# A change to a kernel

A Trainium2 kernel in Tile for eight cores. Each change is traced through the code before it is run; then its result is given, and at the end why.

## The inputs

From the reference program:

~~~python
kernel_name = 'mk_vit_tower_d1_tok_img1024_r4_7aa954'
~~~

The reference program's inputs, by name, type and shape, before any split over the cores:

~~~text
x: bfloat16 [64, 96, 96, 3]
L0_tok_W: bfloat16 [768, 256]
L0_attn_latent_w: bfloat16 [256, 72]
L0_attn_latent_b: bfloat16 [72]
L0_attn_Wd_w: bfloat16 [16, 256, 72]
L0_attn_Wd_b: bfloat16 [16, 72]
L0_attn_out_w: bfloat16 [1152, 256]
L0_attn_out_b: bfloat16 [256]
L0_ffn_w_gate: bfloat16 [1024, 256]
L0_ffn_w_up: bfloat16 [1024, 256]
L0_ffn_w_down: bfloat16 [256, 1024]
~~~

## The kernel

This version passes the check below.

~~~python
from contextlib import ExitStack
import ml_dtypes
import numpy as np
import concourse.bass as bass
from concourse import mybir
BF = mybir.dt.bfloat16
F16 = mybir.dt.float16
F32 = mybir.dt.float32
ALU = mybir.AluOpType
ACT = mybir.ActivationFunctionType
AX = mybir.AxisListType
T = 36
H, L, C, I = 16, 72, 256, 1024
CH = [(0, 3), (3, 3), (6, 2)]
MAGIC = 1536.0
GSC = 2.0 ** -10
EIGHT = ("core_a", "core_b", "hbm")
def input_shard_spec():
    return {
        "x": (EIGHT, None, None, None),
        "L0_ffn_w_gate": (EIGHT, None),
        "L0_ffn_w_up": (EIGHT, None),
        "L0_ffn_w_down": (None, EIGHT),
    }
def _const_np():
    m = np.zeros((128, 128 + 14 * T), np.float32)
    m[:, :128] = np.eye(128)
    mk = m[:, 128:].reshape(128, 14, T)
    s = np.arange(T)
    for p in range(128):
        for g in range(12):
            mk[p, g] = np.where(s <= 8 * (g % 4) + p // 16, 0.0, -1e30)
        for g in (12, 13):
            mk[p, g] = np.where(s <= 32 + (p % 64) // 16, 0.0, -1e30)
    return m.astype(ml_dtypes.bfloat16)
class Sched:
    LAT = {"PE": 200, "V": 170, "S": 170, "G": 170}
    WARM = 5100
    def __init__(self, engines, psum, fill):
        self.fill = fill
        self.engines = engines
        self.psum = psum
        self.ops = []
        self.chunk = 0
    def op(self, eng, cost, fn, r=(), w=(), alloc=None, at=0, lat=0, chunk=None):
        self.ops.append(dict(eng=eng, cost=cost, fn=fn, r=list(r), w=list(w), alloc=alloc, at=at, lat=lat, chunk=self.chunk if chunk is None else chunk, i=len(self.ops)))
    @staticmethod
    def cost(op, e):
        n, k = op["cost"] if isinstance(op["cost"], tuple) else (op["cost"], 1)
        if e == "PE":
            return n / 1.95
        if e == "V":
            return 70 + n / 0.96 / k
        if e == "S":
            return 70 + n / 1.2
        return 100 + n / 0.9
    def prepare(self):
        ops = self.ops
        writers, users = {}, {}
        for o in ops:
            o["deps"] = set()
            for k in o["r"]:
                assert k in writers, (k, o["i"])
                o["deps"].update(writers[k])
                users.setdefault(k, []).append(o["i"])
            for k in o["w"]:
                writers.setdefault(k, []).append(o["i"])
                users.setdefault(k, []).append(o["i"])
            o["deps"].discard(o["i"])
            o["c"] = {e: self.cost(o, e) for e in (("V", "S") if o["eng"] == "VS" else (o["eng"],))}
        self.users = users
        self.succ = succ = {o["i"]: [] for o in ops}
        for o in ops:
            for d in o["deps"]:
                succ[d].append(o["i"])
        self.tail = tail = {}
        for o in reversed(ops):
            e = min(o["c"], key=o["c"].get)
            tail[o["i"]] = o["c"][e] + self.LAT[e] + o["lat"] + max((tail[s] for s in succ[o["i"]]), default=0)
        banks = {o["alloc"][1] for o in ops if o["alloc"]}
        for o in ops:
            o["banks"] = [k for k in o["r"] if k in banks and o["eng"] != "PE"]
    def plan(self, prio, near=200):
        ops, users = self.ops, self.users
        held = {}
        free = {e: 0.0 for e in self.LAT}
        free["PE"] = 600.0
        done, out = {}, []
        slots = {t: [None] * n for t, n in self.psum.items()}
        turn = {t: 0 for t in self.psum}
        need = {o["i"]: len(o["deps"]) for o in ops}
        ready = {o["i"]: o["at"] for o in ops if not o["deps"]}
        while ready:
            cand = []
            for i, rd in ready.items():
                o = ops[i]
                if o["alloc"]:
                    tag = o["alloc"][0]
                    sl = slots[tag]
                    prev = sl[turn[tag] % len(sl)]
                    if prev is not None:
                        us = users[prev]
                        if any(u not in done for u in us):
                            continue
                        rd = max(rd, max(done[u] for u in us))
                for k in o["banks"]:
                    if k in held:
                        rd = max(rd, held[k] + 100)
                for e, c in o["c"].items():
                    st = rd if rd > free[e] else free[e]
                    if e == "PE" and st < self.WARM:
                        c *= 1.63
                    cand.append((st, st + c, prio[i], i, e))
            assert cand, "stuck"
            first = min(cand)[0] + near
            best = max((c for c in cand if c[0] <= first), key=lambda c: (c[2], -c[1], -c[3]))
            st, en, _, i, e = min((c for c in cand if c[3] == best[3]), key=lambda c: c[1])
            o = ops[i]
            if o["alloc"]:
                tag, key = o["alloc"]
                slots[tag][turn[tag] % len(slots[tag])] = key
                turn[tag] += 1
            for k in o["banks"]:
                held[k] = en
            free[e] = en
            done[i] = en + self.LAT[e] + o["lat"]
            out.append((st, en, i, e))
            del ready[i]
            for s in self.succ[i]:
                need[s] -= 1
                if not need[s]:
                    ready[s] = max([ops[s]["at"]] + [done[d] for d in ops[s]["deps"]])
        assert len(out) == len(ops), "stuck"
        return max(done.values()), out
    def default(self, bonus=8000):
        return [self.tail[o["i"]] + bonus * (2 - o["chunk"]) for o in self.ops]
    def emit(self, order):
        last = 600.0
        for st, en, i, e in order:
            if e == "PE":
                if last < self.WARM:
                    self.fill(int((min(st, self.WARM) - last) * 0.95 / 214))
                gap = st - max(last, self.WARM)
                if gap > 250:
                    self.fill(int((gap - 100) * 0.55 / 131))
                last = en
            self.ops[i]["fn"](self.engines[e])
def kernel(tc, ins, outs):
    nc = tc.nc
    x = ins["x"]
    out = outs[0]
    V, S, G, PE = nc.vector, nc.scalar, nc.gpsimd, nc.tensor
    with ExitStack() as ctx:
        big = ctx.enter_context(tc.sbuf_pool(name="big", bufs=1))
        p_tr = ctx.enter_context(tc.psum_pool(name="p_tr", bufs=2))
        p_g = ctx.enter_context(tc.psum_pool(name="p_g", bufs=4))
        p_w = ctx.enter_context(tc.psum_pool(name="p_w", bufs=1))
        p_s = ctx.enter_context(tc.psum_pool(name="p_s", bufs=1))
        ctx.enter_context(tc.manual_schedule())
        def sb(shape, dt, name):
            return big.tile(shape, dt, name=name)
        cidm = sb([128, 128 + 14 * T], BF, "cidm")
        idt = nc.inline_tensor(_const_np(), name="const_c")
        wsh = sb([128, 3, 256], BF, "wsh")
        bl = sb([32, L], BF, "bl")
        xs = sb([128, 3, 592], BF, "xs")
        wt = sb([128, 8, C], BF, "wt")
        lw = sb([128, 2, L], BF, "lw")
        wd = sb([128, H, 2, L], BF, "wd")
        obr = sb([128, C], BF, "obr")
        ow = sb([128, H, C], BF, "ow")
        zz = sb([128, 256], BF, "zz")
        xv = x.rearrange("b h w c -> (b h) (w c)").rearrange("(t p two) f -> p t (two f)", p=128, two=2)
        wv = ins["L0_tok_W"].rearrange("(p2 two qc) h -> two qc p2 h", two=2, qc=48)
        sync = nc.sync
        nc.scalar.preload_act_table_set("natural_log_exp_and_others")
        sync.dma_start(out=xs[:, 0, 0:576], in_=xv[:, 0])
        sync.dma_start(out=cidm[:, 0:128], in_=idt[:, 0:128])
        V.memset(zz[:], 0.0)
        V.memset(wt[32:64], 0.0)
        G.memset(wt[96:128], 0.0)
        V.memset(xs[:, :, 576:592], 0.0)
        V.memset(bl[:], 0.0)
        V.memset(obr[:], 0.0)
        V.memset(ow[64:128], 0.0)
        sync.dma_start(out=xs[:, 1, 0:576], in_=xv[:, 1])
        sync.dma_start(out=wt[0:48], in_=wv[0])
        sync.dma_start(out=wt[64:112], in_=wv[1])
        sync.dma_start(out=wsh[:, 0], in_=ins["L0_ffn_w_gate"][:, :])
        sync.dma_start(out=wsh[:, 1], in_=ins["L0_ffn_w_up"][:, :])
        sync.dma_start(out=wsh[:, 2].rearrange("p (k i) -> p k i", k=2), in_=ins["L0_ffn_w_down"].rearrange("(k p) i -> p k i", k=2))
        sync.dma_start(out=lw[:], in_=ins["L0_attn_latent_w"].rearrange("(p k) l -> p k l", k=2))
        sync.dma_start(out=xs[:, 2, 0:576], in_=xv[:, 2])
        for q in range(2):
            sync.dma_start(out=wd[:, 8 * q:8 * q + 8].rearrange("p h k l -> p h (k l)"),
                           in_=ins["L0_attn_Wd_w"][8 * q:8 * q + 8].rearrange("h (p k) l -> p h (k l)", k=2))
        sync.dma_start(out=bl[0:16], in_=ins["L0_attn_Wd_b"][:, :])
        sync.dma_start(out=bl[16:17], in_=ins["L0_attn_latent_b"].rearrange("(o l) -> o l", o=1))
        sync.dma_start(out=cidm[:, 128:], in_=idt[:, 128:])
        nc.sync.dma_start(out=ow[:L], in_=ins["L0_attn_out_w"].rearrange("(h l) c -> l h c", h=H))
        sync.dma_start(out=obr[0:1, :], in_=ins["L0_attn_out_b"].rearrange("(o l) -> o l", o=1))
        ident = cidm[:, 0:128]
        mask = cidm[:, 128:]
        identh = sb([128, 128], F16, "identh")
        onesf = sb([128, 128], F32, "onesf")
        e0 = sb([128, 128], BF, "e0")
        epsb = sb([128, 1], F32, "epsb")
        magb = sb([128, 1], F32, "magb")
        G.memset(epsb[:], 1e-5)
        G.memset(magb[:], -MAGIC)
        lne = sb([128, 1], F32, "lne")
        G.memset(lne[:], float(np.log(1e-5)))
        zTs = [sb([128, H, n * T], BF, f"zT{c}") for c, (i0, n) in enumerate(CH)]
        G.memset(onesf[:], 1.0)
        G.memset(e0[:], 0.0)
        G.memset(e0[0:1, :], 1.0)
        kvB, Ps = [], []
        for c, (i0, n) in enumerate(CH):
            kvB.append(sb([L, n, 192], BF, f"kvB{c}"))
            G.memset(kvB[c][:], 0.0)
        for c, (i0, n) in enumerate(CH):
            Ps.append(sb([128, 14 if n == 3 else 10, 64], BF, f"P{c}"))
            G.memset(Ps[c][:], 0.0)
        spare = p_w.tile([128, 512], F32, name="w")
        def fill(n):
            for i in range(n):
                PE.matmul(spare[:, 0:256], lhsT=zz[:, 0:128], rhs=zz[:], start=True, stop=True)
        sc = Sched({"PE": PE, "V": V, "S": S, "G": G}, {"tr": 2, "g": 4, "s": 1}, fill)
        op = sc.op
        pool = {"tr": p_tr, "g": p_g, "s": p_s}
        env = {}
        def copy(e, dst, src):
            if e is S:
                S.copy(dst, src)
            else:
                V.tensor_copy(dst, src)
        op("V", (128, 4), lambda e: V.tensor_copy(identh[:], ident), r=[], w=["identh"], at=3000)
        for c, (i0, n) in enumerate(CH):
            op("G", 1400, lambda e, c=c: G.memset(zTs[c][64:128], 0.0), w=[f"zT_{c}"], at=[6500, 8500, 12000][c])
        bT = sb([L, 8, H], BF, "bT")
        lbc = sb([L, 1], F32, "lbc")
        def f(e):
            env["pb"] = p_tr.tile([128, 1024], BF, name="tr")
            PE.transpose(env["pb"][:L, 0:32], bl[:], ident[:32, :32])
        op("PE", 64, f, w=["pb"], alloc=("tr", "pb"), at=10500)
        def f(e):
            V.tensor_copy(bT[:], env["pb"][:L, 0:16].unsqueeze(1).to_broadcast([L, 8, H]))
            V.tensor_copy(lbc[:], env["pb"][:L, 16:17])
        op("V", 220, f, r=["pb"], w=["bT", "lbc"])
        asum = sb([128, 3], F32, "asum")
        asums = sb([128, 8, 3], F32, "asums")
        op("V", 768, lambda e: V.tensor_reduce(out=asum[:], in_=wsh[:], axis=AX.X, op=ALU.add, apply_absolute_value=True), w=["asum"], at=5900, chunk=1)
        def f(e):
            with tc.collective(replica_groups=[list(range(8))], shared_outs=[asums[:]], sems=1) as cc:
                inc = cc.remote_dma_broadcast_einops(asums[:], asum[:], remote_sem=cc.sems[0], repeat="R p f -> S p R f")
                cc.wait_inc(cc.sems[0], inc, acquire=[asums[:]])
        op("G", 100, f, r=["asum"], w=["asums"], lat=3500)
        def f(e):
            env["pw"] = p_g.tile([128, 512], F32, name="g")
            PE.matmul(env["pw"][:, 0:24], lhsT=onesf[:], rhs=asums[:].rearrange("p r f -> p (r f)"), start=True, stop=True)
        op("PE", 256, f, r=["asums"], w=["pw"], alloc=("g", "pw"))
        mw = sb([128, 3], F32, "mw")
        rw = sb([128, 3], F32, "rw")
        K0 = sb([128, 1], F32, "K0")
        cdn = sb([128, 1], F32, "cdn")
        tq = sb([128, 3, 256], F16, "tq")
        tq2 = sb([128, 3, 256], F16, "tq2")
        tern = sb([128, 3, 256], BF, "tern")
        terns = sb([128, 8, 3, 256], BF, "terns")
        def f(e):
            V.tensor_reduce(out=mw[:], in_=env["pw"][:, 0:24].rearrange("p (r f) -> p f r", f=3), axis=AX.X, op=ALU.add)
            V.tensor_scalar(out=mw[:], in0=mw[:], scalar1=1.0 / (I * C), scalar2=1e-5, op0=ALU.mult, op1=ALU.max)
            V.reciprocal(rw[:], mw[:])
        op("V", 400, f, r=["pw"], w=["mw"], chunk=1)
        def f(e):
            for i in range(3):
                G.tensor_scalar(out=tq[:, i], in0=wsh[:, i], scalar1=rw[:, i:i + 1], scalar2=MAGIC, op0=ALU.mult, op1=ALU.add)
        op("G", 1200, f, r=["mw"], w=["tq"])
        op("V", (768, 4), lambda e: V.tensor_scalar(out=tq2[:], in0=tq[:], scalar1=MAGIC + 1.0, scalar2=MAGIC - 1.0, op0=ALU.min, op1=ALU.max), r=["tq"], w=["tq2"], chunk=1)
        def f(e):
            G.tensor_tensor(out=K0[:], in0=mw[:, 0:1], in1=mw[:, 0:1], op=ALU.mult)
            G.tensor_tensor(out=K0[:], in0=K0[:], in1=mw[:, 1:2], op=ALU.mult)
            G.tensor_scalar(out=K0[:], in0=K0[:], scalar1=2.0 ** 30 / 127.0 ** 3, scalar2=0.0, op0=ALU.mult, op1=ALU.add)
            G.tensor_scalar(out=cdn[:], in0=mw[:, 2:3], scalar1=1.0, scalar2=0.0, op0=ALU.mult, op1=ALU.add)
        op("G", 600, f, r=["mw"], w=["K0"])
        def f(e):
            env["ptw"] = p_tr.tile([128, 1024], F16, name="tr")
            for i in range(3):
                for k in range(2):
                    PE.transpose(env["ptw"][:, (2 * i + k) * 128:(2 * i + k + 1) * 128], tq2[:, i, 128 * k:128 * k + 128], identh[:])
        op("PE", 800, f, r=["tq2", "identh"], w=["ptw"], alloc=("tr", "ptw"))
        def f(e):
            d, s_ = tern[:].rearrange("p a b -> p (a b)"), env["ptw"][:, 0:768]
            if e is S:
                S.activation(d, s_, ACT.Identity, bias=magb[:])
            else:
                V.tensor_scalar(out=d, in0=s_, scalar1=-MAGIC, scalar2=None, op0=ALU.add)
        op("VS", 768, f, r=["ptw"], w=["tern"])
        def f(e):
            with tc.collective(replica_groups=[list(range(8))], shared_outs=[terns[:]], sems=1) as cc:
                inc = cc.remote_dma_broadcast_einops(terns[:].rearrange("p r a b -> p r (a b)"), tern[:].rearrange("p a b -> p (a b)"), remote_sem=cc.sems[0], repeat="R p f -> S p R f")
                cc.wait_inc(cc.sems[0], inc, acquire=[terns[:]])
        op("G", 100, f, r=["tern"], w=["terns"], lat=5500)
        xt = sb([128, 8, 48, 6], BF, "xt")
        xtf = xt[:].rearrange("q e g x -> q e (g x)")
        for t in range(3):
            def f(e, t=t):
                ps = env[f"px{t}"] = p_tr.tile([128, 1024], BF, name="tr")
                for px in range(6):
                    for k in range(2):
                        PE.transpose(ps[64 * k:64 * k + 64, px * 128:px * 128 + 128], xs[:, t, 288 * k + px * 48:288 * k + px * 48 + 64], ident)
            op("PE", 800, f, w=[f"px{t}"], alloc=("tr", f"px{t}"), chunk=[0, 0, 1][t], at=[2700, 3400, 6200][t])
            def f(e, t=t):
                src = env[f"px{t}"][:, 0:768].rearrange("q (x g e) -> q x g e", x=6, g=16)
                dst = xt[:, :, 16 * t:16 * t + 16, :].rearrange("q e g x -> q x g e")
                for hf in range(2):
                    copy(e, dst[:, 3 * hf:3 * hf + 3], src[:, 3 * hf:3 * hf + 3])
            op("VS", 840, f, r=[f"px{t}"], w=[f"xt{t}"], chunk=[0, 0, 1][t])
        xneed = [["xt0", "xt1"], ["xt1", "xt2"], ["xt2"]]
        of = [None] * 3
        ov = out.rearrange("(r b) t h -> r (b t) h", r=8)
        every = [sb([n * T, 8, C], BF, f"ev{c}") for c, (i0, n) in enumerate(CH)]
        def gather(c, i0, n):
            if "cc" not in env:
                env["cm"] = tc.collective(replica_groups=[list(range(8))], shared_outs=[e[:] for e in every], sems=3)
                env["cc"] = env["cm"].__enter__()
            cc = env["cc"]
            inc = cc.remote_dma_broadcast_einops(every[c][:], of[c][:n * T], remote_sem=cc.sems[c], repeat="R p f -> S p R f")
            cc.wait_inc(cc.sems[c], inc, acquire=[every[c][:]])
            nc.sync.dma_start(out=ov[:, i0 * T:(i0 + n) * T, :].rearrange("r p h -> p r h"), in_=every[c][:])
        for c, (i0, n) in enumerate(CH):
            sc.chunk = c
            _chunk(c, i0, n, locals())
        for c, (i0, n) in enumerate(CH):
            op("G", 200, lambda e, c=c, i0=i0, n=n: gather(c, i0, n), r=[f"of_{c}"], w=[f"out{c}"], lat=4000)
        sc.prepare()
        _, order = sc.plan(sc.default())
        sc.emit(order)
        if "cc" in env:
            env["cm"].__exit__(None, None, None)
def _chunk(c, i0, n, o):
    op, sb, env, copy = o["op"], o["sb"], o["env"], o["copy"]
    V, S, G, PE = o["V"], o["S"], o["G"], o["PE"]
    ident, identh, mask, e0, obr, epsb = o["ident"], o["identh"], o["mask"], o["e0"], o["obr"], o["epsb"]
    p_tr, p_g, p_s = o["p_tr"], o["p_g"], o["p_s"]
    terns, bT, lbc, wt, lw, wd, ow, xtf = o["terns"], o["bT"], o["lbc"], o["wt"], o["lw"], o["wd"], o["ow"], o["xtf"]
    K0, cdn, Ps, of = o["K0"], o["cdn"], o["Ps"], o["of"]
    kvB = o["kvB"][c]
    m = n * T
    t0 = i0 * T
    K = lambda s: f"{s}_{c}"
    ps = lambda s: env[K(s)]
    h0 = sb([128, C], F32, K("h0"))
    st = sb([128, 6], F32, K("st"))
    mv = sb([128, 2], F32, K("mv"))
    lnv = sb([128, 1], F32, K("lnv"))
    rstd = sb([128, 1], F32, K("rstd"))
    nn = sb([128, C], BF, K("nn"))
    nT = sb([128, 2, 128], BF, K("nT"))
    def f(e):
        p = env[K("tok")] = p_g.tile([128, 512], F32, name="g")
        for k in range(8):
            PE.matmul(p[:m, :C], lhsT=xtf[:, k, t0:t0 + m], rhs=wt[:, k, :], start=(k == 0), stop=(k == 7))
    op("PE", 8 * 256, f, r=o["xneed"][c], w=[K("tok")], alloc=("g", K("tok")), at=5100)
    def f(e):
        V.bn_stats(st[:m], ps("tok")[:m, :C])
        V.bn_aggr(mv[:m], st[:m])
    op("V", 445, f, r=[K("tok")], w=[K("mv")])
    op("S", 256, lambda e: S.copy(h0[:m], ps("tok")[:m, :C]), r=[K("tok"), K("mv")], w=[K("h0")])
    def f(e):
        S.activation(lnv[:m], mv[:m, 1:2], ACT.Ln, bias=epsb[:m])
        S.activation(rstd[:m], lnv[:m], ACT.Exp, scale=-0.5)
    op("S", 420, f, r=[K("mv")], w=[K("rstd")])
    op("V", 245, lambda e: V.tensor_scalar(out=nn[:m], in0=h0[:m], scalar1=mv[:m, 0:1], scalar2=rstd[:m, 0:1], op0=ALU.subtract, op1=ALU.mult),
       r=[K("h0"), K("rstd")], w=[K("nn")])
    def f(e):
        p = env[K("pn")] = p_tr.tile([128, 1024], BF, name="tr")
        nv = nn[:m].rearrange("t (p k) -> t k p", k=2)
        for k in range(2):
            PE.transpose(p[:, 128 * k:128 * k + m], nv[:, k], ident[:m, :m])
    op("PE", 2 * m, f, r=[K("nn")], w=[K("pn")], alloc=("tr", K("pn")))
    op("VS", (2 * m, 2), lambda e: copy(e, nT[:, :, :m], ps("pn")[:, 0:256].rearrange("p (k t) -> p k t", k=2)[:, :, :m]), r=[K("pn")], w=[K("nT")])
    kvz = sb([128, 2, n, L], BF, K("kvz"))
    def f(e):
        p = env[K("pkv")] = p_g.tile([128, 512], F32, name="g")
        for k in range(2):
            PE.matmul(p[:L, :m], lhsT=lw[:, k, :], rhs=nT[:, k, :m], start=(k == 0), stop=(k == 1))
    op("PE", 2 * m, f, r=[K("nT")], w=[K("pkv")], alloc=("g", K("pkv")), at=4500)
    def f(e):
        src = ps("pkv")[:L, :m].rearrange("l (i t) -> l i t", i=n)
        if e is S:
            S.activation(kvB[:, :, 64:100], src, ACT.Identity, bias=lbc[:, 0:1])
        else:
            V.tensor_scalar(out=kvB[:, :, 64:100], in0=src, scalar1=lbc[:, 0:1], scalar2=None, op0=ALU.add)
    op("VS", m + 70, f, r=[K("pkv"), "lbc"], w=[K("kvB")])
    def f(e):
        p = env[K("pkz")] = p_tr.tile([128, 1024], BF, name="tr")
        pv = p[:, 0:2 * n * L].rearrange("p (two i l) -> p two i l", two=2, i=n)
        for p_ in range(2):
            for a in range(n):
                PE.transpose(pv[:, p_, a], kvB[:, a, 64 * (1 - p_):64 * (1 - p_) + 128], ident[:L, :L])
    op("PE", 2 * n * L, f, r=[K("kvB")], w=[K("pkz")], alloc=("tr", K("pkz")))
    op("VS", (2 * n * L, 2), lambda e: copy(e, kvz[:].rearrange("p two i l -> p (two i l)"), ps("pkz")[:, 0:2 * n * L]), r=[K("pkz")], w=[K("kvz")])
    qT = sb([L, n * T, H], BF, K("qT"))
    for g in range(4):
        def f(e, g=g):
            p = env[K(f"pq{g}")] = p_g.tile([128, 512], F32, name="g")
            for j in range(4):
                for k in range(2):
                    PE.matmul(p[:L, j * m:(j + 1) * m], lhsT=wd[:, 4 * g + j, k, :], rhs=nT[:, k, :m], start=(k == 0), stop=(k == 1))
        op("PE", 8 * m, f, r=[K("nT")], w=[K(f"pq{g}")], alloc=("g", K(f"pq{g}")), at=[8600, 10200][g // 2])
        op("VS", 4 * m, lambda e, g=g: copy(e, qT[:, :, 4 * g:4 * g + 4].rearrange("l t h -> l h t"), ps(f"pq{g}")[:L, :4 * m].rearrange("l (h t) -> l h t", h=4)),
           r=[K(f"pq{g}")], w=[K("qT")])
    qTf = qT[:].rearrange("l t h -> l (t h)")
    ng = 14 if n == 3 else 9
    ngp = 14 if n == 3 else 10
    P = Ps[c]
    bTf = bT[:].rearrange("l t h -> l (t h)")
    def half(a):
        return 4 * n + a // 2, 64 * (a % 2)
    def f(e):
        p = env[K("S")] = p_s.tile([128, 512], F32, name="s")
        sv = p[:, :ng * T].rearrange("p (g s) -> p g s", g=ng)
        if n == 3:
            PE.matmul(p[:, :ng * T], lhsT=ident, rhs=mask, start=True, stop=False, skip_group_check=True)
        else:
            PE.matmul(p[:, :8 * T], lhsT=ident, rhs=mask[:, 0:8 * T], start=True, stop=False, skip_group_check=True)
            PE.matmul(p[:, 8 * T:9 * T], lhsT=ident, rhs=mask[:, 12 * T:13 * T], start=False, stop=False, skip_group_check=True)
        for a in range(n):
            kr = kvB[:, a, 64:100]
            PE.matmul(sv[:, 4 * a:4 * a + 4], lhsT=bTf, rhs=kr.unsqueeze(1).to_broadcast([L, 4, T]), start=False, stop=False, skip_group_check=True)
        for a in range(n):
            g, r0 = half(a)
            PE.matmul(sv[r0:r0 + 64, g], lhsT=bTf[:, 0:64], rhs=kvB[:, a, 64:100], start=False, stop=False, skip_group_check=True)
    op("PE", ng * T * 2 + 240, f, r=[K("kvB"), "bT"], w=[K("S")], alloc=("s", K("S")))
    def f(e):
        sv = ps("S")[:, :ng * T].rearrange("p (g s) -> p g s", g=ng)
        for a in range(n):
            for j in range(4):
                PE.matmul(sv[:, 4 * a + j], lhsT=qTf[:, a * 576 + 128 * j:a * 576 + 128 * j + 128], rhs=kvB[:, a, 64:100], start=False, stop=True, skip_group_check=True)
        for a in range(n):
            g, r0 = half(a)
            PE.matmul(sv[r0:r0 + 64, g], lhsT=qTf[:, a * 576 + 512:a * 576 + 576], rhs=kvB[:, a, 64:100], start=False, stop=True, skip_group_check=True)
    op("PE", 5 * n * 64 + 200, f, r=[K("qT"), K("S")], w=[K("S1")])
    nmx = sb([128, 14], BF, K("nmx"))
    ssum = sb([128, 14], F32, K("ssum"))
    rs = sb([128, 14], F32, K("rs"))
    def svw():
        return ps("S")[:, :ng * T].rearrange("p (g s) -> p g s", g=ng)
    op("V", ng * T, lambda e: V.tensor_reduce(out=nmx[:, :ng], in_=svw(), axis=AX.X, op=ALU.max, negate=True), r=[K("S1"), K("S")], w=[K("nmx")])
    op("PE", ng * T, lambda e: PE.matmul(svw(), lhsT=ident, rhs=nmx[:, :ng].unsqueeze(2).to_broadcast([128, ng, T]), start=False, stop=True, skip_group_check=True),
       r=[K("nmx"), K("S")], w=[K("S2")])
    op("S", ng * T, lambda e: S.activation(svw(), svw(), ACT.Exp, scale=0.25), r=[K("S2"), K("S")], w=[K("S3")])
    def f(e):
        V.tensor_reduce(out=ssum[:, :ng], in_=svw(), axis=AX.X, op=ALU.add)
        V.reciprocal(rs[:, :ng], ssum[:, :ng])
        V.tensor_tensor(out=P[:, :ng, 0:T], in0=svw(), in1=rs[:, :ng].unsqueeze(2).to_broadcast([128, ng, T]), op=ALU.mult)
    op("V", 2 * ng * T + 450, f, r=[K("S3"), K("S")], w=[K("P")])
    PT = sb([128, 7, 128], BF, K("PT"))
    np_ = ngp // 2
    def f(e):
        p = env[K("pP")] = p_tr.tile([128, 1024], BF, name="tr")
        for i in range(np_):
            PE.transpose(p[:, 128 * i:128 * i + 128], P[:, 2 * i:2 * i + 2, :].rearrange("p g s -> p (g s)"), ident)
    op("PE", np_ * 128, f, r=[K("P")], w=[K("pP")], alloc=("tr", K("pP")))
    PTf = PT[:].rearrange("p i r -> p (i r)")
    op("VS", (128 * np_, 2), lambda e: copy(e, PTf[:, :128 * np_], ps("pP")[:, :128 * np_]), r=[K("pP")], w=[K("PT")])
    zTf = o["zTs"][c]
    zT = zTf[:L]
    def f(e):
        p = env[K("psh")] = p_g.tile([128, 512], F32, name="g")
        for a in range(n):
            g = 4 * n + a // 2
            c0 = (g // 2) * 128 + 64 * (a % 2)
            PE.matmul(p[:L, 64 * a:64 * a + 64], lhsT=kvz[:, g % 2, a, :], rhs=PTf[:, c0:c0 + 64], start=True, stop=True)
    op("PE", n * 64, f, r=[K("PT"), K("kvz")], w=[K("psh")], alloc=("g", K("psh")))
    def f(e):
        copy(e, zT.rearrange("l h (a t) -> l a t h", a=n)[:, :, 32:36, :], ps("psh")[:L, 0:64 * n].rearrange("l (a t h) -> l a t h", a=n, h=H))
    op("VS", n * 64, f, r=[K("psh")], w=[K("zT")])
    for a in range(n):
        def f(e, a=a):
            p = env[K(f"py{a}")] = p_g.tile([128, 512], F32, name="g")
            pv = p[:L].rearrange("l (i two r) -> l two i r", i=2, two=2)
            for par in range(2):
                PE.matmul(pv[:, par], lhsT=kvz[:, par, a, :], rhs=PTf[:, 256 * a:256 * a + 256], start=True, stop=True)
        op("PE", 512, f, r=[K("PT"), K("kvz")], w=[K(f"py{a}")], alloc=("g", K(f"py{a}")))
        op("VS", 512, lambda e, a=a: copy(e, zT[:, :, a * T:a * T + 32].rearrange("l h t -> l t h"), ps(f"py{a}")[:L].rearrange("l (t h) -> l t h", h=H)),
           r=[K(f"py{a}")], w=[K("zT")])
    h1 = sb([128, C], F32, K("h1"))
    def f(e):
        p = env[K("po")] = p_g.tile([128, 512], F32, name="g")
        PE.matmul(p[:m, :C], lhsT=e0[:, :m], rhs=obr[:], start=True, stop=False)
        for h in range(H):
            PE.matmul(p[:m, :C], lhsT=zTf[:, h, :], rhs=ow[:, h, :], start=False, stop=(h == H - 1))
    op("PE", 17 * 256, f, r=[K("zT")], w=[K("po")], alloc=("g", K("po")), at=12500)
    op("V", 256, lambda e: V.tensor_tensor(out=h1[:m], in0=ps("po")[:m, :C], in1=h0[:m], op=ALU.add), r=[K("po"), K("h0")], w=[K("h1")])
    st2 = sb([128, 6], F32, K("st2"))
    mv2 = sb([128, 2], F32, K("mv2"))
    ln2 = sb([128, 1], F32, K("ln2"))
    rs2 = sb([128, 1], F32, K("rs2"))
    n2 = sb([128, C], F32, K("n2"))
    am = sb([128, 1], F32, K("am"))
    cx = sb([128, 1], F32, K("cx"))
    rx = sb([128, 1], F32, K("rx"))
    kk = sb([128, 1], F32, K("kk"))
    xq = sb([128, C], F16, K("xq"))
    xqT = sb([128, 2, 128], BF, K("xqT"))
    def f(e):
        V.bn_stats(st2[:m], h1[:m])
        V.bn_aggr(mv2[:m], st2[:m])
    op("V", 445, f, r=[K("h1")], w=[K("mv2")])
    def f(e):
        S.activation(ln2[:m], mv2[:m, 1:2], ACT.Ln, bias=epsb[:m])
        S.activation(rs2[:m], ln2[:m], ACT.Exp, scale=-0.5)
    op("S", 420, f, r=[K("mv2")], w=[K("rs2")])
    th = sb([128, 1], F32, K("th"))
    op("S", 140, lambda e: S.activation(th[:m], ln2[:m], ACT.Exp, scale=0.5, bias=o["lne"][:m]), r=[K("rs2")], w=[K("th")])
    def f(e):
        if e is S:
            S.activation(n2[:m], h1[:m], ACT.Identity, scale=-1.0, bias=mv2[:m, 0:1])
        else:
            e.tensor_scalar(out=n2[:m], in0=h1[:m], scalar1=-1.0, scalar2=mv2[:m, 0:1], op0=ALU.mult, op1=ALU.add)
    op("VS", (270, 1.5), f, r=[K("mv2"), K("h1")], w=[K("n2")])
    op("V", 260, lambda e: V.tensor_reduce(out=am[:m], in_=n2[:m], axis=AX.X, op=ALU.max, apply_absolute_value=True), r=[K("n2")], w=[K("am")])
    def f(e):
        V.tensor_scalar(out=rx[:m], in0=am[:m], scalar1=th[:m, 0:1], scalar2=-1.0 / 127.0, op0=ALU.max, op1=ALU.mult)
        V.reciprocal(rx[:m], rx[:m])
        V.tensor_scalar(out=xq[:m], in0=n2[:m], scalar1=rx[:m, 0:1], scalar2=MAGIC, op0=ALU.mult, op1=ALU.add)
    op("V", 256 + 370, f, r=[K("am"), K("th")], w=[K("xq")])
    k5 = sb([128, 1], F32, K("k5"))
    kc = sb([128, 1], F32, K("kc"))
    t2 = sb([128, 1], F32, K("t2"))
    def f(e):
        G.tensor_scalar(out=cx[:m], in0=am[:m], scalar1=rs2[:m, 0:1], scalar2=1e-5, op0=ALU.mult, op1=ALU.max)
        G.tensor_tensor(out=kk[:m], in0=cx[:m], in1=cx[:m], op=ALU.mult)
        G.tensor_tensor(out=cx[:m], in0=cx[:m], in1=K0[:m], op=ALU.mult)
        G.tensor_tensor(out=kk[:m], in0=kk[:m], in1=cx[:m], op=ALU.mult)
        G.tensor_scalar(out=k5[:m], in0=kk[:m], scalar1=1e5, scalar2=0.0, op0=ALU.mult, op1=ALU.add)
        G.tensor_tensor(out=kc[:m], in0=kk[:m], in1=cdn[:m], op=ALU.mult)
    op("G", 1200, f, r=[K("am"), K("rs2"), "K0"], w=[K("kk")])
    op("V", 30, lambda e: V.reciprocal(t2[:m], k5[:m]), r=[K("kk")], w=[K("t2")])
    def f(e):
        p = env[K("pxq")] = p_tr.tile([128, 1024], F16, name="tr")
        for k in range(2):
            PE.transpose(p[:, 128 * k:128 * k + m], xq[:m, 128 * k:128 * k + 128], identh[:m, :m])
    op("PE", 2 * m, f, r=[K("xq"), "identh"], w=[K("pxq")], alloc=("tr", K("pxq")))
    op("V", (2 * m, 2), lambda e: V.tensor_scalar(out=xqT[:, :, :m], in0=ps("pxq")[:, 0:256].rearrange("p (k t) -> p k t", k=2)[:, :, :m], scalar1=-MAGIC, scalar2=127.0, op0=ALU.add, op1=ALU.min),
       r=[K("pxq")], w=[K("xqT")])
    ab = sb([128, I], F32, K("ab"))
    ub = sb([128, I], F16, K("ub"))
    bb = sb([128, I], F16, K("bb"))
    hb = sb([128, I], F16, K("hb"))
    for q in range(2):
        cs = slice(512 * q, 512 * q + 512)
        for w in range(2):
            def f(e, q=q, w=w):
                p = env[K(f"gu{q}{w}")] = p_g.tile([128, 512], F32, name="g")
                for k in range(2):
                    PE.matmul(p[:m], lhsT=xqT[:, k, :m], rhs=terns[:, 4 * q:4 * q + 4, w, 128 * k:128 * k + 128], start=(k == 0), stop=(k == 1))
            op("PE", 1024, f, r=[K("xqT"), "terns"], w=[K(f"gu{q}{w}")], alloc=("g", K(f"gu{q}{w}")))
        op("S", 512, lambda e, q=q, cs=cs: S.activation(ab[:m, cs], ps(f"gu{q}0")[:m], ACT.Relu, scale=GSC), r=[K(f"gu{q}0")], w=[K(f"ab{q}")])
        op("S", 540, lambda e, cs=cs: S.activation(bb[:m, cs], ab[:m, cs], ACT.Square), r=[K(f"ab{q}")], w=[K(f"bb{q}")])
        op("S", 512, lambda e, q=q, cs=cs: S.activation(ub[:m, cs], ps(f"gu{q}1")[:m], ACT.Copy, scale=GSC), r=[K(f"gu{q}1")], w=[K(f"ub{q}")])
        op("V", (512, 2), lambda e, cs=cs: V.tensor_tensor(out=hb[:m, cs], in0=ub[:m, cs], in1=bb[:m, cs], op=ALU.mult), r=[K(f"ub{q}"), K(f"bb{q}")], w=[K(f"hb{q}")])
    hm = sb([128, 2], F32, K("hm"))
    rt = sb([128, 1], F32, K("rt"))
    dd = sb([128, 1], F32, K("dd"))
    od = sb([128, 1], F32, K("od"))
    hq = sb([128, I], F16, K("hq"))
    hqT = sb([128, 8, 128], BF, K("hqT"))
    for q in range(2):
        op("V", 512, lambda e, q=q: V.tensor_reduce(out=hm[:m, q:q + 1], in_=hb[:m, 512 * q:512 * q + 512], axis=AX.X, op=ALU.max, apply_absolute_value=True), r=[K(f"hb{q}")], w=[K(f"hm{q}")])
    op("V", 30, lambda e: V.tensor_scalar(out=hm[:m, 0:1], in0=hm[:m, 0:1], scalar1=t2[:m, 0:1], scalar2=None, op0=ALU.max), r=[K("hm0"), K("t2")], w=[K("hmt")])
    def f(e):
        V.tensor_scalar(out=dd[:m], in0=hm[:m, 1:2], scalar1=hm[:m, 0:1], scalar2=1.0 / 127.0, op0=ALU.max, op1=ALU.mult)
        V.reciprocal(rt[:m], dd[:m])
        V.tensor_scalar(out=hq[:m], in0=hb[:m], scalar1=rt[:m, 0:1], scalar2=MAGIC, op0=ALU.mult, op1=ALU.add)
    op("V", 755, f, r=[K("hmt"), K("hm1"), K("hb0"), K("hb1")], w=[K("hq")])
    op("S", 140, lambda e: S.activation(od[:m], dd[:m], ACT.Identity, scale=kc[:m]), r=[K("hq"), K("kk")], w=[K("od")])
    def f(e):
        p = env[K("phq")] = p_tr.tile([128, 1024], F16, name="tr")
        for k in range(8):
            PE.transpose(p[:, 128 * k:128 * k + m], hq[:m, 128 * k:128 * k + 128], identh[:m, :m])
    op("PE", 8 * m, f, r=[K("hq"), "identh"], w=[K("phq")], alloc=("tr", K("phq")))
    for q in range(2):
        op("V", (4 * m, 2), lambda e, q=q: V.tensor_scalar(out=hqT[:, 4 * q:4 * q + 4, :m], in0=ps("phq")[:].rearrange("p (k t) -> p k t", k=8)[:, 4 * q:4 * q + 4, :m], scalar1=-MAGIC, scalar2=127.0, op0=ALU.add, op1=ALU.min),
           r=[K("phq")], w=[K(f"hqT{q}")])
    ofc = of[c] = sb([128, C], BF, K("of"))
    def f(e):
        p = env[K("pd")] = p_g.tile([128, 512], F32, name="g")
        for k in range(4):
            PE.matmul(p[:m, :C], lhsT=hqT[:, k, :m], rhs=terns[:, k, 2], start=(k == 0), stop=False)
    op("PE", 4 * 256, f, r=[K("hqT0"), "terns"], w=[K("pd")], alloc=("g", K("pd")))
    def f(e):
        for k in range(4, 8):
            PE.matmul(ps("pd")[:m, :C], lhsT=hqT[:, k, :m], rhs=terns[:, k, 2], start=False, stop=(k == 7))
    op("PE", 4 * 256, f, r=[K("hqT1"), K("pd")], w=[K("pd")])
    op("V", 315, lambda e: V.scalar_tensor_tensor(out=ofc[:m], in0=ps("pd")[:m, :C], scalar=od[:m, 0:1], in1=h1[:m], op0=ALU.mult, op1=ALU.add),
       r=[K("pd"), K("od"), K("h1")], w=[K("of")])
~~~

## The check

Each version is built for the chip and then run in the instruction-level simulator with its race detector on. The run must end, and the outputs must be finite and agree with the reference within bounds. A version can fail by a data race, a semaphore race, a deadlock, NaN or inf, wrong values, a read of memory that it has not written, or a refusal by the build. The simulator fills memory that was never written with NaN and refuses most reads of bytes that still belong to an earlier tile. Tile gives a tile its slot at its first write; tiles of one tag take their slots in the order in which the code first writes them, while other ready work may be reordered; a deadlock over slots is found when the kernel is built.

## Change 1, to the kernel above

~~~diff
--- before.py
+++ after.py
@@ -23,18 +23,14 @@
         "L0_ffn_w_down": (None, EIGHT),
     }
 def _const_np():
-    m = np.zeros((128, 128 + 14 * T), np.float32)
+    m = np.zeros((128, 128 + T * H + T), np.float32)
     m[:, :128] = np.eye(128)
-    mk = m[:, 128:].reshape(128, 14, T)
-    s = np.arange(T)
-    for p in range(128):
-        for g in range(12):
-            mk[p, g] = np.where(s <= 8 * (g % 4) + p // 16, 0.0, -1e30)
-        for g in (12, 13):
-            mk[p, g] = np.where(s <= 32 + (p % 64) // 16, 0.0, -1e30)
+    key, query = np.arange(T)[:, None], np.arange(T)[None, :]
+    m[:T, 128:128 + T * H] = np.repeat(np.where(key <= query, 0.0, -1e30), H, axis=1)
+    m[:T, 128 + T * H:] = np.eye(T)
     return m.astype(ml_dtypes.bfloat16)
 class Sched:
-    LAT = {"PE": 200, "V": 170, "S": 170, "G": 170}
+    LAT = {"PE": 200, "V": 170, "S": 170, "G": 170, "D": 0}
     WARM = 5100
     def __init__(self, engines, psum, fill):
         self.fill = fill
@@ -53,7 +49,7 @@
             return 70 + n / 0.96 / k
         if e == "S":
             return 70 + n / 1.2
-        return 100 + n / 0.9
+        return 100 + n / 0.9 if e == "G" else n
     def prepare(self):
         ops = self.ops
         writers, users = {}, {}
@@ -144,7 +140,8 @@
                 if gap > 250:
                     self.fill(int((gap - 100) * 0.55 / 131))
                 last = en
-            self.ops[i]["fn"](self.engines[e])
+            if e != "D":
+                self.ops[i]["fn"](self.engines[e])
 def kernel(tc, ins, outs):
     nc = tc.nc
     x = ins["x"]
@@ -159,7 +156,7 @@
         ctx.enter_context(tc.manual_schedule())
         def sb(shape, dt, name):
             return big.tile(shape, dt, name=name)
-        cidm = sb([128, 128 + 14 * T], BF, "cidm")
+        cidm = sb([128, 128], BF, "cidm")
         idt = nc.inline_tensor(_const_np(), name="const_c")
         wsh = sb([128, 3, 256], BF, "wsh")
         bl = sb([32, L], BF, "bl")
@@ -181,7 +178,6 @@
         G.memset(wt[96:128], 0.0)
         V.memset(xs[:, :, 576:592], 0.0)
         V.memset(bl[:], 0.0)
-        V.memset(obr[:], 0.0)
         V.memset(ow[64:128], 0.0)
         sync.dma_start(out=xs[:, 1, 0:576], in_=xv[:, 1])
         sync.dma_start(out=wt[0:48], in_=wv[0])
@@ -196,14 +192,16 @@
                            in_=ins["L0_attn_Wd_w"][8 * q:8 * q + 8].rearrange("h (p k) l -> p h (k l)", k=2))
         sync.dma_start(out=bl[0:16], in_=ins["L0_attn_Wd_b"][:, :])
         sync.dma_start(out=bl[16:17], in_=ins["L0_attn_latent_b"].rearrange("(o l) -> o l", o=1))
-        sync.dma_start(out=cidm[:, 128:], in_=idt[:, 128:])
+        kvA = sb([L + T, 8, 192], BF, "kvA")
+        qTA = sb([L + T, 8 * T, H], BF, "qTA")
+        G.memset(kvA[:], 0.0)
+        sync.dma_start(out=kvA[L:L + T, :, 64:100], in_=idt[0:T, 128 + T * H:].unsqueeze(1).to_broadcast([T, 8, T]))
+        sync.dma_start(out=qTA[L:L + T].rearrange("s (i t) h -> s i (t h)", i=8), in_=idt[0:T, 128:128 + T * H].unsqueeze(1).to_broadcast([T, 8, T * H]))
         nc.sync.dma_start(out=ow[:L], in_=ins["L0_attn_out_w"].rearrange("(h l) c -> l h c", h=H))
-        sync.dma_start(out=obr[0:1, :], in_=ins["L0_attn_out_b"].rearrange("(o l) -> o l", o=1))
+        sync.dma_start(out=obr[:], in_=ins["L0_attn_out_b"].rearrange("(o l) -> o l", o=1).to_broadcast([128, C]))
         ident = cidm[:, 0:128]
-        mask = cidm[:, 128:]
         identh = sb([128, 128], F16, "identh")
         onesf = sb([128, 128], F32, "onesf")
-        e0 = sb([128, 128], BF, "e0")
         epsb = sb([128, 1], F32, "epsb")
         magb = sb([128, 1], F32, "magb")
         G.memset(epsb[:], 1e-5)
@@ -212,12 +210,7 @@
         G.memset(lne[:], float(np.log(1e-5)))
         zTs = [sb([128, H, n * T], BF, f"zT{c}") for c, (i0, n) in enumerate(CH)]
         G.memset(onesf[:], 1.0)
-        G.memset(e0[:], 0.0)
-        G.memset(e0[0:1, :], 1.0)
-        kvB, Ps = [], []
-        for c, (i0, n) in enumerate(CH):
-            kvB.append(sb([L, n, 192], BF, f"kvB{c}"))
-            G.memset(kvB[c][:], 0.0)
+        Ps = []
         for c, (i0, n) in enumerate(CH):
             Ps.append(sb([128, 14 if n == 3 else 10, 64], BF, f"P{c}"))
             G.memset(Ps[c][:], 0.0)
@@ -332,7 +325,9 @@
             sc.chunk = c
             _chunk(c, i0, n, locals())
         for c, (i0, n) in enumerate(CH):
-            op("G", 200, lambda e, c=c, i0=i0, n=n: gather(c, i0, n), r=[f"of_{c}"], w=[f"out{c}"], lat=4000)
+            op("G", 200, lambda e, c=c, i0=i0, n=n: gather(c, i0, n), r=[f"of_{c}"], w=[f"bc{c}"], lat=400)
+            op("D", 410 * n, None, r=[f"bc{c}"], w=[f"ev{c}"], lat=1500)
+            op("D", 440 * n, None, r=[f"ev{c}"], w=[f"out{c}"], lat=1900)
         sc.prepare()
         _, order = sc.plan(sc.default())
         sc.emit(order)
@@ -341,11 +336,12 @@
 def _chunk(c, i0, n, o):
     op, sb, env, copy = o["op"], o["sb"], o["env"], o["copy"]
     V, S, G, PE = o["V"], o["S"], o["G"], o["PE"]
-    ident, identh, mask, e0, obr, epsb = o["ident"], o["identh"], o["mask"], o["e0"], o["obr"], o["epsb"]
+    ident, identh, epsb = o["ident"], o["identh"], o["epsb"]
     p_tr, p_g, p_s = o["p_tr"], o["p_g"], o["p_s"]
     terns, bT, lbc, wt, lw, wd, ow, xtf = o["terns"], o["bT"], o["lbc"], o["wt"], o["lw"], o["wd"], o["ow"], o["xtf"]
     K0, cdn, Ps, of = o["K0"], o["cdn"], o["Ps"], o["of"]
-    kvB = o["kvB"][c]
+    kvX = o["kvA"][:, i0:i0 + n]
+    kvB = kvX[:L]
     m = n * T
     t0 = i0 * T
     K = lambda s: f"{s}_{c}"
@@ -401,7 +397,8 @@
                 PE.transpose(pv[:, p_, a], kvB[:, a, 64 * (1 - p_):64 * (1 - p_) + 128], ident[:L, :L])
     op("PE", 2 * n * L, f, r=[K("kvB")], w=[K("pkz")], alloc=("tr", K("pkz")))
     op("VS", (2 * n * L, 2), lambda e: copy(e, kvz[:].rearrange("p two i l -> p (two i l)"), ps("pkz")[:, 0:2 * n * L]), r=[K("pkz")], w=[K("kvz")])
-    qT = sb([L, n * T, H], BF, K("qT"))
+    qX = o["qTA"][:, i0 * T:(i0 + n) * T]
+    qT = qX[:L]
     for g in range(4):
         def f(e, g=g):
             p = env[K(f"pq{g}")] = p_g.tile([128, 512], F32, name="g")
@@ -411,7 +408,7 @@
         op("PE", 8 * m, f, r=[K("nT")], w=[K(f"pq{g}")], alloc=("g", K(f"pq{g}")), at=[8600, 10200][g // 2])
         op("VS", 4 * m, lambda e, g=g: copy(e, qT[:, :, 4 * g:4 * g + 4].rearrange("l t h -> l h t"), ps(f"pq{g}")[:L, :4 * m].rearrange("l (h t) -> l h t", h=4)),
            r=[K(f"pq{g}")], w=[K("qT")])
-    qTf = qT[:].rearrange("l t h -> l (t h)")
+    qTf = qX.rearrange("l t h -> l (t h)")
     ng = 14 if n == 3 else 9
     ngp = 14 if n == 3 else 10
     P = Ps[c]
@@ -421,27 +418,24 @@
     def f(e):
         p = env[K("S")] = p_s.tile([128, 512], F32, name="s")
         sv = p[:, :ng * T].rearrange("p (g s) -> p g s", g=ng)
-        if n == 3:
-            PE.matmul(p[:, :ng * T], lhsT=ident, rhs=mask, start=True, stop=False, skip_group_check=True)
-        else:
-            PE.matmul(p[:, :8 * T], lhsT=ident, rhs=mask[:, 0:8 * T], start=True, stop=False, skip_group_check=True)
-            PE.matmul(p[:, 8 * T:9 * T], lhsT=ident, rhs=mask[:, 12 * T:13 * T], start=False, stop=False, skip_group_check=True)
         for a in range(n):
             kr = kvB[:, a, 64:100]
-            PE.matmul(sv[:, 4 * a:4 * a + 4], lhsT=bTf, rhs=kr.unsqueeze(1).to_broadcast([L, 4, T]), start=False, stop=False, skip_group_check=True)
+            PE.matmul(sv[:, 4 * a:4 * a + 4], lhsT=bTf, rhs=kr.unsqueeze(1).to_broadcast([L, 4, T]), start=(a == 0), stop=False, skip_group_check=True)
         for a in range(n):
             g, r0 = half(a)
             PE.matmul(sv[r0:r0 + 64, g], lhsT=bTf[:, 0:64], rhs=kvB[:, a, 64:100], start=False, stop=False, skip_group_check=True)
-    op("PE", ng * T * 2 + 240, f, r=[K("kvB"), "bT"], w=[K("S")], alloc=("s", K("S")))
+        if n % 2:
+            PE.matmul(sv[64:128, 4 * n + n // 2], lhsT=bTf[:, 0:64], rhs=kvB[:, n - 1, 64:100], start=False, stop=False, skip_group_check=True)
+    op("PE", ng * T + 120, f, r=[K("kvB"), "bT"], w=[K("S")], alloc=("s", K("S")))
     def f(e):
         sv = ps("S")[:, :ng * T].rearrange("p (g s) -> p g s", g=ng)
         for a in range(n):
             for j in range(4):
-                PE.matmul(sv[:, 4 * a + j], lhsT=qTf[:, a * 576 + 128 * j:a * 576 + 128 * j + 128], rhs=kvB[:, a, 64:100], start=False, stop=True, skip_group_check=True)
+                PE.matmul(sv[:, 4 * a + j], lhsT=qTf[:, a * 576 + 128 * j:a * 576 + 128 * j + 128], rhs=kvX[:, a, 64:100], start=False, stop=True, skip_group_check=True)
         for a in range(n):
             g, r0 = half(a)
-            PE.matmul(sv[r0:r0 + 64, g], lhsT=qTf[:, a * 576 + 512:a * 576 + 576], rhs=kvB[:, a, 64:100], start=False, stop=True, skip_group_check=True)
-    op("PE", 5 * n * 64 + 200, f, r=[K("qT"), K("S")], w=[K("S1")])
+            PE.matmul(sv[r0:r0 + 64, g], lhsT=qTf[:, a * 576 + 512:a * 576 + 576], rhs=kvX[:, a, 64:100], start=False, stop=True, skip_group_check=True)
+    op("PE", 5 * n * 64 + 200, f, r=[K("qT"), K("S")], w=[K("S1")], at=13000)
     nmx = sb([128, 14], BF, K("nmx"))
     ssum = sb([128, 14], F32, K("ssum"))
     rs = sb([128, 14], F32, K("rs"))
@@ -487,13 +481,14 @@
         op("VS", 512, lambda e, a=a: copy(e, zT[:, :, a * T:a * T + 32].rearrange("l h t -> l t h"), ps(f"py{a}")[:L].rearrange("l (t h) -> l t h", h=H)),
            r=[K(f"py{a}")], w=[K("zT")])
     h1 = sb([128, C], F32, K("h1"))
+    h0b = sb([128, C], F32, K("h0b"))
+    op("G", 540, lambda e: G.tensor_tensor(out=h0b[:m], in0=h0[:m], in1=o["obr"][:m], op=ALU.add), r=[K("h0")], w=[K("h0b")], at=14000)
     def f(e):
         p = env[K("po")] = p_g.tile([128, 512], F32, name="g")
-        PE.matmul(p[:m, :C], lhsT=e0[:, :m], rhs=obr[:], start=True, stop=False)
         for h in range(H):
-            PE.matmul(p[:m, :C], lhsT=zTf[:, h, :], rhs=ow[:, h, :], start=False, stop=(h == H - 1))
-    op("PE", 17 * 256, f, r=[K("zT")], w=[K("po")], alloc=("g", K("po")), at=12500)
-    op("V", 256, lambda e: V.tensor_tensor(out=h1[:m], in0=ps("po")[:m, :C], in1=h0[:m], op=ALU.add), r=[K("po"), K("h0")], w=[K("h1")])
+            PE.matmul(p[:m, :C], lhsT=zTf[:, h, :], rhs=ow[:, h, :], start=(h == 0), stop=(h == H - 1))
+    op("PE", 16 * 256, f, r=[K("zT")], w=[K("po")], alloc=("g", K("po")), at=12500)
+    op("V", 256, lambda e: V.tensor_tensor(out=h1[:m], in0=ps("po")[:m, :C], in1=h0b[:m], op=ALU.add), r=[K("po"), K("h0b")], w=[K("h1")])
     st2 = sb([128, 6], F32, K("st2"))
     mv2 = sb([128, 2], F32, K("mv2"))
     ln2 = sb([128, 1], F32, K("ln2"))
~~~

### Trace

1. The diff in order.
 - `_const_np`: becomes [128, 740]. Columns 0:128 are the identity, 128:704 a 36-row mask, 704:740 a 36×36 identity.
 - `Sched`: gains a modelled engine "D" (LAT, cost, skipped in `emit`).
 - `cidm`: shrinks to [128, 128].
 - `obr`: loses its memset and is filled by a broadcast DMA. `e0` and `mask` go.
 - `kvA` [108, 8, 192] and `qTA` [108, 288, 16] replace per-chunk `kvB` and `qT`. A G memset and two sync DMAs are added.
 - Gather ops get "D" followers.
 - The score matmuls lose the mask matmul; `start` moves to `a == 0`, and one n-odd matmul is added. S1 contracts 108 rows and has `at=13000`.
 - `h0b` is new on G, and the `po` group starts at `h == 0`.

2. Constant. `key <= query` is [36, 36] and `np.repeat(..., H, axis=1)` gives [36, 576] with column t*16+h, which fits `m[:T, 128:704]`. The slice 128+T*H = 704 to 740 is 36 wide, the shape of `np.eye(T)`. Slices `idt[:, 0:128]`, `idt[0:T, 704:]` and `idt[0:T, 128:704]` are all in range.

3. "D" in the scheduler. `return 100 + n / 0.9 if e == "G" else n` parses as (100 + n/0.9) for G and n for D. `free` is built from `LAT`, so `free["D"]` exists. D ops read `bc{c}` and `ev{c}`, which earlier ops write, so the assertion in `prepare` holds. `emit` tests `if e != "D"` before evaluating `self.engines[e]` and the `None` function, so neither is touched. Nothing is lost on the chip side: `gather` still issues broadcast, `wait_inc` and output DMA itself.

4. Does the changed plan allow a wrong G order? The op `G.memset(zTs[c][64:128])` overlaps rows 64:72 of the later `zT` copies, and no declared edge puts it first. It has `at` 6500, 8500 and 12000 and the chunk-0 bonus. The copies need S1, now `at=13000`, then max, exp, normalise, transpose and value matmuls. Between 12000 and that chain's end, G carries short work (`tq` about 1433, `K0` about 767, `kk`, the `terns` collective about 211), and `h0b` comes in at 14000 or later. The c=2 memset (about 1656) is therefore placed well before chunk 2's copies, and the later S1 widens that margin.

5. `kvA` writers. `G.memset(kvA[:], 0.0)` covers 108 partitions × 1536. The sync DMA then writes partitions 72:108, all 8 images, columns 64:100, shape [36, 8, 36] on both sides. It overlaps the memset on another engine; both go through tracked tiles, so the DMA waits for the memset. That memset waits for nothing, so the sync queue cannot stick there. Chunk copies write `kvB[:, :, 64:100]` with `kvB = kvX[:L]`: rows 0:72 and images 0:3, 3:6, 6:8. These are disjoint from the DMA rows and from each other.

6. `qTA` writers. `qTA[72:108].rearrange("s (i t) h -> s i (t h)", i=8)` is [36, 8, 576], and the source is [36, 576] broadcast to the same shape. Rows 0:72 come from four copies per chunk, `qT[:, :, 4*g:4*g+4]`, g = 0..3, covering h 0..15 for t in 0:108, 108:216 and 216:288. Every byte of `qX` read by S1 is thus written. S1 declares only `qT` and `S`, so is the DMA ordered before PE? The plan does not know the DMA, but it was traced earlier on the same tile and Tile emits the semaphore wait for PE.

7. Mask arithmetic. For image a and block j, lhsT is `qTf[:, a*576+128*j : +128]`, 108×128, and rhs is `kvX[:, a, 64:100]`, 108×36. Rows 72:108 contribute sum over s' of mask[s', (t,h)]·eye[s', s] = mask[s, (t,h)]: 0 for s ≤ t, -1e30 otherwise. The other products are -1e30·0, which is zero, not NaN. Block j=1, p=20: t = 8+1 = 9, as in the old rule 8*(g%4)+p//16. The last 64 columns start at 512, so t = 32 + p//16, again the old rule. Both operands start at partition 0.

8. Written bits in the `s` bank, n=3. a=0 with start=True writes columns 0:144 on 128 partitions and clears the bank's bits. a=1 writes 144:288 and a=2 writes 288:432, finding clear bits and overwriting. Halves: a=0 is group 12 rows 0:64, a=1 group 12 rows 64:128, a=2 group 13 rows 0:64. Is group 13 rows 64:128 left unwritten, now that the mask matmul is gone? `if n % 2` writes `sv[64:128, 4*n + n//2]` = group 13, rows 64:128, with the bias scores of image 2. Bits are per 32-partition quadrant and column, so rows 64:128 of group 13 are clear and get overwritten. The Trainium skill's PSUM page describes this idiom: `first_mm` once in the bank, later groups overwrite where bits are clear. n=2: ng=9, group 8 holds both halves, all 324 columns covered.

9. Those spare rows reach `tensor_reduce`, the `nmx` matmul, Exp and `P`. They hold finite scores, their sum is at least about 1, and `P` is finite. `psh` for a=1 reads PT columns 832:896, where partitions 64:128 hold the spare rows' values; `kvz[:, 0, ...]` is zero in partitions 64:128, since `kvB` columns 128:192 were memset. The product is zero.

10. Transposes read `kvB[:, a, 0:128]` and `[64:192]` on 72 rows: columns 0:64 and 100:192 keep the zeros, and no identity row 72:108 enters. `kvz` is unchanged.

11. Bias. `obr[:]` is filled on all 128 partitions from a [1, 256] DRAM view broadcast to [128, 256]; the old DMA into the same bf16 tile needed no cast, and neither does this. `h0b = h0 + obr` on G has SBUF operands only, [m, 256], so the no-PSUM rule holds. It declares `h0`; `obr` is covered by the tracked DMA. `h1` reads `po` and `h0b`, giving the same sum as before. `po` now starts at h=0 with start=True over `[:m, :C]` and 15 further adds.

12. Neighbours and names. `h0b` on G sits beside `kk` and possibly an open gather; each core sends before its `wait_inc`, and all cores share one order, so no cycle forms. `locals()` at the `_chunk` call includes `kvA`, `qTA`, `obr` and `lne`; no read of `mask`, `e0` or `o["kvB"]` remains. SBUF grows by 3072 for `h0b` and shrinks by 1008 + 256, a small net change.

13. Weighing. No step ends in a fault. The riskiest new access is the unmasked group 13 rows 64:128, closed by `if n % 2:` and its matmul; next is S1's read of rows 72:108, closed by the two tracked DMAs from `idt`. The remaining doubt is builder acceptance of the broadcast DMAs, against which nothing printed speaks. The forecast is a pass.

Verdict before the run: it passes the check (chance of passing: 86 in 100).

### Result

The version passed the check.

## Why change 1 passed

A near version read memory that it had not written, or went out of bounds:

~~~text
concourse.bass_interp.WorkerFailure: Worker process crashed during simulation: 1 (exit code 1), 2 (exit code 1), 3 (exit code 1), 4 (exit code 1), 5 (exit code 1), 6 (exit code 1), 7 (exit code 1), 8 (exit code 1)
Worker 1 raised RuntimeError: Attempt to read data for psum tensor s_493 (id: 18) accessed memory that's partially uninitialized
(The other workers' errors are in this exception's `raised`, and on stderr.)
~~~

From that version to this one:

~~~diff
--- before.py
+++ after.py
@@ -425,4 +425,6 @@
             g, r0 = half(a)
             PE.matmul(sv[r0:r0 + 64, g], lhsT=bTf[:, 0:64], rhs=kvB[:, a, 64:100], start=False, stop=False, skip_group_check=True)
+        if n % 2:
+            PE.matmul(sv[64:128, 4 * n + n // 2], lhsT=bTf[:, 0:64], rhs=kvB[:, n - 1, 64:100], start=False, stop=False, skip_group_check=True)
     op("PE", ng * T + 120, f, r=[K("kvB"), "bT"], w=[K("S")], alloc=("s", K("S")))
     def f(e):
~~~

The place most easily broken is the score bank `s` for the chunks with `n == 3`. The removed matmul with `rhs=mask` wrote all 14 groups on 128 partitions. The new writes cover groups 0 to 11 fully, group 12 through images 0 and 1, and group 13 only in rows 0:64, for image 2. Yet `svw()` spans all `ng` groups on 128 partitions, so the max `tensor_reduce`, the Exp and the sum read group 13 rows 64:128.

The matmul under `if n % 2:` writes those rows: `sv[64:128, 4 * n + n // 2]` is group 13. The near version lacks exactly these two lines, and its message reports a partly uninitialized read of psum tensor `s_493`. It names no instruction; the first reader, the max `tensor_reduce`, is likely. The deciding rule, no read of unwritten bytes, comes from the check and the message. The Trainium skill's PSUM page supports the rest: after one `first_mm` in the bank, a matmul without it overwrites where the bit is clear. The spare rows therefore hold finite scores, and they later meet the zeros of `kvz[:, 0, a, :]` in partitions 64:128. For `n == 2`, images 0 and 1 fill group 8 and nothing is spare.

The trace in hindsight. The forecast was right. Step 8 decided it, by asking about group 13 rows 64:128, and step 9 followed those rows to a zero product. Recounted: 740 constant columns, column ranges 432 and 324, PT columns 832:896, and SBUF growth of 3072 against 1008 + 256 bytes all hold. Step 4 rests on an estimate of the planner's order, not on a declared edge; the run found no wrong values on its plan. The doubt left in step 13, whether the builder takes the broadcast DMAs, is settled by the pass. Behaviour on a chip: not run.

To carry over. When a full-width matmul that opened a PSUM bank is removed, list the partitions and columns the remaining matmuls write, for odd and even counts, and compare them with the whole range later instructions read, padding rows included.
